# A change to a kernel

A Trainium2 kernel in Tile for eight cores. Each change is traced through the code before it is run; then its result is given, and at the end why.

## The inputs

From the reference program:

~~~python
kernel_name = 'mk_decoder_postln_d1_seqx_r4_aee5e3'
~~~

The reference program's inputs, by name, type and shape, before any split over the cores:

~~~text
x: bfloat16 [8, 256, 256]
ctx_1024: bfloat16 [8, 256, 256]
L0_attn_A_log: bfloat16 [256, 16]
L0_attn_W_B: bfloat16 [16, 256]
L0_attn_W_C: bfloat16 [256, 16]
L0_attn_D_skip: bfloat16 [256]
L0_attn_log_dt: bfloat16 [256]
L0_attn_W_in: bfloat16 [512, 256]
L0_attn_b_in: bfloat16 [512]
L0_attn_W_out: bfloat16 [256, 256]
L0_attn_b_out: bfloat16 [256]
L0_attn_ln_g: bfloat16 [256]
L0_attn_ln_b: bfloat16 [256]
L0_xattn_igate_w: bfloat16 [8, 768]
L0_xattn_igate_b: bfloat16 [8]
L0_xattn_fgate_w: bfloat16 [8, 768]
L0_xattn_fgate_b: bfloat16 [8]
L0_xattn_norm_w: bfloat16 [256]
L0_ffn_gate_w: bfloat16 [6, 256]
L0_ffn_gate_b: bfloat16 [6]
L0_ffn_ew1: bfloat16 [6, 256, 256]
L0_ffn_ew2: bfloat16 [6, 256, 256]
L0_ffn_ew3: bfloat16 [6, 256, 256]
L0_ffn_fc1: bfloat16 [256, 256]
L0_ffn_fc2: bfloat16 [256, 256]
L0_ffn_fc3: bfloat16 [256, 256]
~~~

## The kernel

This version passes the check below.

~~~python
import math
import numpy as np
import concourse.bass as bass
import concourse.tile as tile
from concourse import mybir
BF = mybir.dt.bfloat16
FH = mybir.dt.float16
F32 = mybir.dt.float32
ALU = mybir.AluOpType
AF = mybir.ActivationFunctionType
X = mybir.AxisListType.X
def input_shard_spec():
    b = (("core_a", "core_b", "hbm"), None, None)
    return {"x": b, "ctx_1024": b}
def _consts():
    import ml_dtypes
    p = np.arange(128)
    bf = ml_dtypes.bfloat16
    h16 = np.float16
    cat = lambda *a: np.concatenate([np.ascontiguousarray(x).view(np.uint16) for x in a], 1).view(bf)
    idn = (p[:, None] == p[None, :]).astype(np.float32)
    flip = ((p[:, None] // 32 == p[None, :] // 32) & (p[:, None] % 32 + p[None, :] % 32 == 31)).astype(h16)
    tau = np.concatenate([-8.0 * np.arange(32), -1.0 * np.arange(8)])[None, :].repeat(128, 0)
    dm = np.zeros((128, 4, 16))
    for g in range(4):
        dm[p, g, 4 * g + p // 32] = 1.0
    caus = (np.arange(32)[None, :] + p[:, None] % 32 >= 31).astype(h16)
    one = cat(idn.astype(bf), flip, tau.astype(bf), dm.reshape(128, 64).astype(bf), caus)
    up = (np.arange(256)[None, :] >= p[:, None]).astype(h16)
    neg = np.where(p[None, :] >= p[:, None], 0.0, -30000.0).astype(bf)
    hm = (p[:, None] // 32 == np.arange(4)[None, :]).astype(bf)
    two = cat(idn.astype(h16), -idn.astype(h16), up, neg, (2 * idn).astype(bf), hm)
    s8 = np.zeros((72, 1024))
    s8[64:72] = np.repeat(np.eye(8), 128, axis=1)
    s8[0:8] = -s8[64:72]
    s8[32:40] = -s8[64:72]
    s8 = s8.astype(bf)
    return one, two, s8
def kernel(tc, ins, outs):
    nc = tc.nc
    V, S, P, T = nc.vector, nc.scalar, nc.gpsimd, nc.tensor
    I = {k.replace("L0_", ""): v for k, v in ins.items()}
    scratch = nc.dram_tensor("toep_scratch", [32 + 16 * 256], FH)
    c1, c2, c3 = _consts()
    c1d, c2d, c3d = (nc.inline_tensor(c, f"kconst{i}") for i, c in enumerate((c1, c2, c3)))
    with tc.sbuf_pool(name="cst", bufs=1) as cp, tc.sbuf_pool(name="wrk", bufs=1) as wp, tc.sbuf_pool(
        name="rot", bufs=4
    ) as rp, tc.psum_pool(name="ps", bufs=5) as pp, tc.psum_pool(name="pf", bufs=2) as pf, tc.psum_pool(name="pj", bufs=1) as pj:
        def sb(shape, dt, name):
            return wp.tile(shape, dt, name=name)
        def ps(shape, dt, name):
            return pp.tile(shape, dt, name=name, tag="ps")
        def ps2(shape, dt, name):
            return pf.tile(shape, dt, name=name, tag="pf")
        with tc.manual_schedule():
            body(nc, tc, I, scratch, (c1d, c2d, c3d), cp, sb, rp, ps, ps2, pj, outs[0])
def body(nc, tc, I, scratch, cdram, cp, sb, rp, ps, ps2, pj, out):
    V, S, P, T = nc.vector, nc.scalar, nc.gpsimd, nc.tensor
    Q, A = nc.sync, nc.scalar
    def load(q, name, shape, src, dt=BF):
        t = cp.tile(shape, dt, name=name)
        q.dma_start(out=t[:], in_=src)
        return t
    def load_t(name, src):
        t = cp.tile([128, src.shape[1] // 128, src.shape[0]], BF, name=name)
        Q.dma_start_transpose(out=t[:], in_=src)
        return t
    tokv = lambda a: a[0, :, :].rearrange("(c p) d -> p c d", p=128)
    mat = lambda a: a[:, :].rearrange("(c p) d -> p c d", p=128)
    S.preload_act_table_set("natural_log_exp_and_others")
    alog = load(Q, "alog", [128, 2, 16], I["attn_A_log"][:, :].rearrange("(c p) s -> p c s", p=128))
    ldt = load(Q, "ldt", [128, 2], I["attn_log_dt"][:].rearrange("(c p) -> p c", p=128))
    x_sb = load(Q, "x_sb", [128, 2, 256], tokv(I["x"]))
    cst = load(Q, "cst", [128, 392], cdram[0][:, :])
    vec = cp.tile([5, 256], BF, name="vec")
    for i, n in enumerate(["attn_ln_g", "attn_ln_b", "attn_D_skip"]):
        P.dma_start(out=vec[i : i + 1, :], in_=I[n][:].unsqueeze(0))
    P.dma_start(out=vec[3:5, :], in_=I["attn_b_in"][:].rearrange("(r d) -> r d", r=2))
    winT = load_t("winT", I["attn_W_in"][:, :])
    wb = load(Q, "wb", [16, 256], I["attn_W_B"][:, :])
    cst2 = load(Q, "cst2", [128, 772], cdram[1][:, :])
    zpad = cp.tile([1, 32], FH, name="zpad")
    V.memset(zpad[:], 0.0)
    Q.dma_start(out=scratch[0:32].unsqueeze(0), in_=zpad[:])
    ctx = load(Q, "ctx", [128, 2, 256], tokv(I["ctx_1024"]))
    wc = load(Q, "wc", [128, 2, 16], I["attn_W_C"][:, :].rearrange("(c p) s -> p c s", p=128))
    order = [6, 0, 1, 2, 3, 4, 5]
    wS = [cp.tile([128, 2, 256], BF, name=f"wS{k}") for k in range(3)]
    wE = [cp.tile([128, 2, 1536], BF, name=f"wE{k}") for k in range(3)]
    def wT(e, k, dc, lo, n):
        return wS[k][:, dc, lo : lo + n] if e == 6 else wE[k][:, dc, 256 * e + lo : 256 * e + lo + n]
    idb = cst[:, 0:128]
    flp = cst[:, 128:256].bitcast(FH)
    tau = cst[:, 256:296]
    dmask = cst[:, 296:360].rearrange("p (g s) -> p g s", g=4)
    caus = cst[:, 360:392].bitcast(FH)
    idh = cst2[:, 0:128].bitcast(FH)
    idn = cst2[:, 128:256].bitcast(FH)
    upw = cst2[:, 256:512].bitcast(FH)
    neg = cst2[:, 512:640]
    two = cst2[:, 640:768]
    hmask = cst2[:, 768:772]
    def cpy(e, o, i):
        if e is S:
            S.copy(out=o, in_=i)
        else:
            e.tensor_copy(out=o, in_=i)
    jk = cp.tile([128, 512], BF, name="jk")
    V.memset(jk[:], 0.0)
    def ps3(shape, dt, name):
        return pj.tile(shape, dt, name=name, tag="pj")
    def warm(n):
        jp = ps3([128, 512], F32, "jp")
        for _ in range(n):
            T.matmul(jp[:], jk[:, 0:128], jk[:], start=True, stop=True)
    def ln_rs(mv, name):
        rs = sb([128, 2], F32, name + "_rs")
        S.activation(out=rs[:], in_=mv[:, :, 1], func=AF.Ln, bias=eps5[:])
        S.activation(out=rs[:], in_=rs[:], func=AF.Exp, scale=-0.5)
        return rs
    def ln_stat(mv, c, src, name):
        st = sb([128, 6], F32, f"{name}{c}_st")
        V.bn_stats(out=st[:], in_=src)
        return lambda: V.bn_aggr(out=mv[:, c, :], in_=st[:])
    def ln_stats(mv, srcs, name):
        for f in [ln_stat(mv, c, s, name) for c, s in enumerate(srcs)]:
            f()
    def ln_apply(o, src, mv, rs, c):
        V.tensor_scalar(out=o, in0=src, scalar1=mv[:, c, 0:1], scalar2=rs[:, c : c + 1], op0=ALU.subtract, op1=ALU.mult)
    eps5 = cp.tile([128, 1], F32, name="eps5")
    V.memset(eps5[:], 1e-5)
    ones16 = cp.tile([128, 16], F32, name="ones16")
    V.memset(ones16[:], 1.0 / 256)
    big = cp.tile([72, 256], BF, name="big")
    V.memset(big[:], 3e38)
    lg8 = cp.tile([128, 2, 8], F32, name="lg8")
    V.memset(lg8[:], -1e30)
    lnb = sb([128, 1], F32, "lnb")
    V.memset(lnb[:], 0.5 * math.log(32.0))
    ngs = cp.tile([128, 256], BF, name="ngs")
    V.memset(ngs[:], 0.0)
    V.memset(ngs[64:72, :], 1.0)
    sel = cp.tile([128, 8, 128], BF, name="sel")
    V.memset(sel[64:128], 0.0)
    nm = sb([128, 256], BF, "nm")
    V.memset(nm[:], 0.0)
    xmT = sb([128, 256], FH, "xmT")
    V.memset(xmT[:], 0.0)
    wcT = sb([128, 256], BF, "wcT")
    V.memset(wcT[:], 0.0)
    rt = [cp.tile([128, 4, 128], BF, name=f"rt{k}") for k in range(4)]
    avg = cp.tile([128, 128], BF, name="avg")
    V.memset(avg[:], 1.0 / 128)
    vaug = sb([128, 2, 8, 65], FH, "vaug")
    V.memset(vaug[:, :, :, 32], 1.0)
    onesb = cp.tile([128, 128], BF, name="onesb")
    V.memset(onesb[:], 1.0)
    warm(9)
    mv0 = sb([128, 2, 2], F32, "ln0_mv")
    lac = sb([128, 2, 17], F32, "lac")
    ela = sb([128, 2, 17], F32, "ela")
    earg = sb([128, 2, 16, 40], F32, "earg")
    pta = sb([128, 2, 16, 32], FH, "pta")
    ptb = sb([128, 2, 16, 8], FH, "ptb")
    V.tensor_scalar(out=lac[:, :, 16], in0=ldt[:], scalar1=math.log(1e-4), scalar2=0.0, op0=ALU.max, op1=ALU.min)
    V.scalar_tensor_tensor(out=lac[:, :, 0:16], in0=alog[:], scalar=30.0, in1=lac[:, :, 16:17].to_broadcast([128, 2, 16]), op0=ALU.min, op1=ALU.add)
    S.activation(out=ela[:], in_=lac[:], func=AF.Exp)
    V.tensor_scalar(out=ela[:, :, 0:16], in0=ela[:, :, 0:16], scalar1=-math.log(1e-8), scalar2=1e-8, op0=ALU.min, op1=ALU.max)
    for c in range(2):
        (V, P)[c].tensor_tensor(
            out=earg[:, c],
            in0=ela[:, c, 0:16].unsqueeze(2).to_broadcast([128, 16, 40]),
            in1=tau.unsqueeze(1).to_broadcast([128, 16, 40]),
            op=ALU.mult,
        )
    ln_stats(mv0, [x_sb[:, 0, :], x_sb[:, 1, :]], "ln0")
    S.activation(out=pta[:, 0], in_=earg[:, 0, :, 0:32], func=AF.Exp)
    S.activation(out=ptb[:, 0], in_=earg[:, 0, :, 32:40], func=AF.Exp)
    S.activation(out=pta[:, 1], in_=earg[:, 1, :, 0:32], func=AF.Exp)
    S.activation(out=ptb[:, 1], in_=earg[:, 1, :, 32:40], func=AF.Exp)
    wps = ps([128, 2, 16], BF, "wps")
    for c in range(2):
        T.transpose(wps[:, c, :], wb[:, c * 128 : c * 128 + 128], idb[0:16, 0:16])
    wbT = sb([128, 2, 16], BF, "wbT")
    V.tensor_copy(out=wbT[:], in_=wps[:])
    aps_ = ps([128, 4, 4, 8], F32, "aps")
    for c in range(2):
        for g in range(4):
            T.matmul(aps_[:, g], pta[:, c, 4 * g : 4 * g + 4, :], ptb[:, c, 4 * g : 4 * g + 4, :], start=c == 0 and g == 0, stop=c == 1, skip_group_check=True)
    a_sb = sb([128, 4, 8], FH, "a_sb")
    for s in range(4):
        r = slice(32 * s, 32 * s + 32)
        V.tensor_scalar(out=a_sb[r], in0=aps_[r, :, s, :], scalar1=1.0 / 256, scalar2=None, op0=ALU.mult)
    Q.dma_start(out=bass.AP(scratch, 32, [[8, 128], [1024, 4], [1, 8]]), in_=a_sb[:])
    ctxT = load_t("ctxT", I["ctx_1024"][0, :, :])
    gw = cp.tile([16, 768], BF, name="gw")
    Q.dma_start(out=gw[0:8, :], in_=I["xattn_igate_w"][:, :])
    Q.dma_start(out=gw[8:16, :], in_=I["xattn_fgate_w"][:, :])
    toep = cp.tile([128, 4, 256], FH, name="toep")
    for s in range(4):
        Q.dma_start(out=toep[32 * s : 32 * s + 32], in_=bass.AP(scratch, 256 * s + 1, [[1, 32], [1024, 4], [1, 256]]))
    woutT = load_t("woutT", I["attn_W_out"][:, :])
    wout = load(Q, "wout", [128, 2, 256], mat(I["attn_W_out"]))
    xT = load_t("xT", I["x"][0, :, :])
    mgw = load(Q, "mgw", [6, 256], I["ffn_gate_w"][:, :])
    mgb = load(Q, "mgb", [128, 6], I["ffn_gate_b"][:].partition_broadcast(128))
    for k in range(3):
        Q.dma_start_transpose(out=wS[k][:], in_=I[f"ffn_fc{k + 1}"][:, :])
    for k in range(3):
        Q.dma_start_transpose(out=wE[k][:], in_=I[f"ffn_ew{(1, 3, 2)[k]}"][:, :, :].rearrange("e i d -> (e i) d"))
    vps = ps([128, 2, 6], BF, "vps")
    for c in range(2):
        T.transpose(vps[:, c, 0:5], vec[:, c * 128 : c * 128 + 128], idb[0:5, 0:5])
    vc = sb([128, 2, 5], F32, "vcols")
    V.tensor_copy(out=vc[:], in_=vps[:, :, 0:5])
    LG, LB, DSK, BI0, BI1 = range(5)
    rs0 = ln_rs(mv0, "ln0")
    xh = sb([128, 2, 256], FH, "xh")
    for c in range(2):
        ln_apply(xh[:, c, :], x_sb[:, c, :], mv0, rs0, c)
    dd = sb([128, 2, 128], FH, "dd")
    for c in range(2):
        P.tensor_scalar(out=dd[:, c, :], in0=idh, scalar1=vc[:, c, DSK : DSK + 1], scalar2=None, op0=ALU.mult)
    vec2 = load(P, "vec2", [128, 2], I["attn_b_out"][:].rearrange("(c p) -> p c", p=128))
    xps = ps([128, 2, 256], FH, "xps")
    for c in range(2):
        for dc in range(2):
            T.transpose(xps[:, dc, c * 128 : c * 128 + 128], xh[:, c, dc * 128 : dc * 128 + 128], flp)
    xnT = sb([128, 2, 256], FH, "xnT")
    for dc in range(2):
        V.tensor_scalar(out=xnT[:, dc, :], in0=xps[:, dc, :], scalar1=vc[:, dc, LG : LG + 1], scalar2=vc[:, dc, LB : LB + 1], op0=ALU.mult, op1=ALU.add)
    xpT = sb([128, 2, 256], FH, "xpT")
    zT = sb([128, 2, 256], FH, "zT")
    xpr = sb([128, 2, 8, 4, 32], FH, "xpr")
    def proj(m):
        q = ps([128, 2, 256], F32, f"xz{m}")
        for ec in range(2):
            for dc in range(2):
                T.matmul(q[:, ec, :], winT[:, dc, 256 * m + ec * 128 : 256 * m + ec * 128 + 128], xnT[:, dc, :], start=dc == 0, stop=dc == 1)
        return q
    q = proj(0)
    b = vc[:, :, BI0 : BI0 + 1]
    V.tensor_scalar(out=xpT[:, 0, :], in0=q[:, 0, :], scalar1=b[:, 0], scalar2=None, op0=ALU.add)
    S.activation(out=xpT[:, 1, :], in_=q[:, 1, :], func=AF.Identity, bias=b[:, 1])
    S.preload_act_table_set("silu_and_others")
    for dc in range(2):
        V.tensor_copy(out=xpr[:, dc], in_=xpT[:, dc, :].rearrange("p (j t) -> p j t", j=8).unsqueeze(2).to_broadcast([128, 8, 4, 32]))
    mis = ps([128, 256], BF, "mis")
    for c in range(2):
        T.transpose(mis[0:16, c * 128 : c * 128 + 128], wc[:, c, :], idb)
    gwT = sb([128, 6, 16], BF, "gwT")
    dps = ps([16, 1], F32, "dps")
    for c in range(2):
        T.matmul(dps[:], ones16[:], ela[:, c, 16:17], start=c == 0, stop=c == 1)
    warm(1)
    V.tensor_copy(out=wcT[0:16, :], in_=mis[0:16, 0:256])
    dtm = sb([16, 1], F32, "dtm")
    V.tensor_copy(out=dtm[:], in_=dps[:])
    bps = ps([128, 8, 16], F32, "bps")
    for j in range(8):
        for dc in range(2):
            T.matmul(bps[:, j, :], xpr[:, dc, j], wbT[:, dc, :], start=dc == 0, stop=dc == 1)
    q = proj(1)
    bm = sb([128, 8, 4, 16], FH, "bm")
    for k in range(2):
        js = slice(4 * k, 4 * k + 4)
        V.tensor_tensor(
            out=bm[:, js], in0=bps[:, js, :].unsqueeze(2).to_broadcast([128, 4, 4, 16]),
            in1=dmask.unsqueeze(1).to_broadcast([128, 4, 4, 16]), op=ALU.mult)
    V.tensor_tensor(out=toep[:, :, 0:32], in0=toep[:, :, 0:32], in1=caus.unsqueeze(1).to_broadcast([128, 4, 32]), op=ALU.mult)
    for ec in range(2):
        S.activation(out=zT[:, ec, :], in_=q[:, ec, :], func=AF.Silu, bias=vc[:, ec, BI1 : BI1 + 1])
    S.preload_act_table_set("natural_log_exp_and_others")
    yp = ps([128, 2, 256], F32, "yp")
    for dc in range(2):
        T.matmul(yp[:, dc, :], dd[:, dc, :], xpT[:, dc, :], start=dc == 0, stop=False, skip_group_check=True)
    gwp = ps2([128, 96], BF, "gwp")
    for k in range(6):
        T.transpose(gwp[:, 16 * k : 16 + 16 * k], gw[:, k * 128 : k * 128 + 128], idb[0:16, 0:16])
    V.tensor_copy(out=gwT[:], in_=gwp[:].rearrange("p (k g) -> p k g", k=6))
    gwT2 = sb([128, 2, 16], BF, "gwT2")
    V.tensor_scalar(out=gwT2[:], in0=gwT[:, 0:2, :], scalar1=2.0, scalar2=None, op0=ALU.mult)
    vsum = sb([128, 2, 8], F32, "vsum")
    V.tensor_reduce(out=vsum[:], in_=ctx[:].rearrange("p c (h e) -> p c h e", h=8), axis=X, op=ALU.add)
    V.tensor_scalar(out=vsum[:], in0=vsum[:], scalar1=1.0 / 32, scalar2=None, op0=ALU.mult)
    bout = load(P, "bout", [128, 256], I["attn_b_out"][:].partition_broadcast(128))
    nw = load(P, "nw", [128, 256], I["xattn_norm_w"][:].partition_broadcast(128))
    gbias = cp.tile([128, 16], BF, name="gbias")
    P.dma_start(out=gbias[:, 0:8], in_=I["xattn_igate_b"][:].partition_broadcast(128))
    P.dma_start(out=gbias[:, 8:16], in_=I["xattn_fgate_b"][:].partition_broadcast(128))
    P.dma_start(out=sel[0:72].rearrange("p h t -> p (h t)"), in_=cdram[2][:, :])
    kTm = sb([128, 2, 4, 256], BF, "kTm")
    for dc in range(2):
        P.tensor_tensor(
            out=kTm[:, dc],
            in0=ctxT[:, dc, :].unsqueeze(1).to_broadcast([128, 4, 256]),
            in1=hmask.unsqueeze(2).to_broadcast([128, 4, 256]),
            op=ALU.mult,
        )
    xm = ps([16, 256], F32, "xm")
    for j in range(8):
        w = 256 - 32 * j
        for g in range(4):
            T.matmul(xm[:, 32 * j : 256], bm[:, j, g, :], toep[:, g, 0:w], start=j == 0 and g == 0, stop=j == 7 and g == 3, skip_group_check=True)
    for c in range(2):
        P.tensor_tensor(
            out=vaug[:, c, :, 0:32],
            in0=ctx[:, c, :].rearrange("p (h e) -> p h e", h=8),
            in1=vsum[:, c, :].unsqueeze(2).to_broadcast([128, 8, 32]),
            op=ALU.subtract,
        )
    for c in range(2):
        P.tensor_tensor(out=vaug[:, c, :, 33:65], in0=vaug[:, c, :, 0:32], in1=nw[:].rearrange("p (h e) -> p h e", h=8), op=ALU.mult)
    for k in range(4):
        P.tensor_copy(out=rt[k][0:64], in_=sel[0:64, 4 * (k % 2) : 4 * (k % 2) + 4, :])
        P.memset(rt[k][64:128], 0.0)
    gxp = ps2([128, 5, 16], F32, "gxp")
    gx = sb([128, 2, 16], FH, "gx")
    sw_g = sb([128, 16], F32, "sw_g")
    cg = sb([128, 2, 16], F32, "cg")
    rev = lambda a: a.rearrange("p (c t) -> p c t", c=8)[:, :, ::-1]
    fwd = lambda a: a.rearrange("p (c t) -> p c t", c=8)
    V.tensor_scalar(out=rev(xmT[0:16, :]), in0=fwd(xm[:]), scalar1=dtm[:, 0:1], scalar2=None, op0=ALU.mult)
    for ec in range(2):
        for oc in range(2):
            T.matmul(gxp[:, ec, :], wout[:, oc, ec * 128 : ec * 128 + 128], gwT[:, oc, :], start=oc == 0, stop=oc == 1)
    for oc in range(2):
        T.matmul(gxp[:, 2, :], onesb[:], gwT[:, oc, :], start=oc == 0, stop=oc == 1)
    for c in range(2):
        for k in range(4):
            T.matmul(gxp[:, 3 + c, :], ctxT[:, k % 2, c * 128 : c * 128 + 128], gwT[:, 2 + k, :], start=k == 0, stop=k == 3)
    for dc in range(2):
        T.matmul(yp[:, dc, :], wcT[:, dc * 128 : dc * 128 + 128], xmT[:], start=False, stop=True, skip_group_check=True)
    hp = ps([128, 2, 256], F32, "hp")
    for c in range(2):
        T.matmul(hp[:, c, :], two, x_sb[:, c, :], start=c == 0, stop=False, skip_group_check=True)
        T.matmul(hp[:, c, :], avg[:], bout[:], start=False, stop=False, skip_group_check=True)
    V.tensor_copy(out=gx[:], in_=gxp[:, 0:2, :])
    V.tensor_scalar(out=sw_g[:], in0=gxp[:, 2, :], scalar1=-1.0, scalar2=None, op0=ALU.mult)
    V.tensor_tensor(out=cg[:], in0=gxp[:, 3:5, :], in1=gbias[:].unsqueeze(1).to_broadcast([128, 2, 16]), op=ALU.add)
    yz = sb([128, 2, 256], FH, "yz")
    for dc in range(2):
        V.tensor_tensor(out=rev(yz[:, dc, :]), in0=fwd(yp[:, dc, :]), in1=fwd(zT[:, dc, :]), op=ALU.mult)
    x1h = sb([128, 2, 256], FH, "x1h")
    mv1 = sb([128, 2, 2], F32, "ln1_mv")
    hg = ps([128, 2, 16], F32, "hg")
    for c in range(2):
        for dc in range(2):
            T.matmul(hg[:, c, :], xT[:, dc, c * 128 : c * 128 + 128], gwT2[:, dc, :], start=c == 0 and dc == 0, stop=False, skip_group_check=True)
            T.matmul(hg[:, c, :], vec2[:, dc : dc + 1].to_broadcast([128, 128]), gwT[:, dc, :], start=False, stop=False, skip_group_check=True)
    for dc in range(2):
        for c in range(2):
            T.matmul(hp[:, c, :], yz[:, dc, c * 128 : c * 128 + 128], woutT[:, dc, :], start=False, stop=dc == 1, skip_group_check=True)
    for dc in range(2):
        for c in range(2):
            T.matmul(hg[:, c, :], yz[:, dc, c * 128 : c * 128 + 128], gx[:, dc, :], start=False, stop=dc == 1, skip_group_check=True)
    ln_stats(mv1, [hp[:, 0, :], hp[:, 1, :]], "ln1")
    rs1 = ln_rs(mv1, "ln1")
    warm(4)
    ga = sb([128, 2, 16], F32, "ga")
    gu = sb([128, 2, 16], F32, "gu")
    for c in range(2):
        V.scalar_tensor_tensor(out=gu[:, c, :], in0=sw_g[:], scalar=mv1[:, c, 0:1], in1=hg[:, c, :], op0=ALU.mult, op1=ALU.add)
    for c in range(2):
        V.scalar_tensor_tensor(out=ga[:, c, :], in0=gu[:, c, :], scalar=rs1[:, c : c + 1], in1=cg[:, c, :], op0=ALU.mult, op1=ALU.add)
    fa = sb([128, 2, 8], F32, "fa")
    V.scalar_tensor_tensor(out=fa[:], in0=ga[:, :, 8:16], scalar=-1.0, in1=ga[:, :, 8:16], op0=ALU.mult, op1=ALU.max)
    nb1 = sb([128, 1], F32, "nb1")
    V.scalar_tensor_tensor(out=nb1[:], in0=mv1[:, 1, 0:1], scalar=-1.0, in1=rs1[:, 1:2], op0=ALU.mult, op1=ALU.mult)
    i16 = sb([128, 2, 8], FH, "i16")
    V.tensor_copy(out=i16[:], in_=ga[:, :, 0:8])
    ln_apply(x1h[:, 0, :], hp[:, 0, :], mv1, rs1, 0)
    S.activation(out=fa[:], in_=fa[:], func=AF.Exp, scale=-1.0)
    S.activation(out=fa[:], in_=fa[:], func=AF.Ln, bias=1.0)
    S.activation(out=x1h[:, 1, :], in_=hp[:, 1, :], func=AF.Identity, scale=rs1[:, 1:2], bias=nb1[:])
    lf = sb([128, 2, 8], FH, "lf")
    V.scalar_tensor_tensor(out=lf[:], in0=ga[:, :, 8:16], scalar=0.0, in1=fa[:], op0=ALU.min, op1=ALU.subtract)
    gtps = [ps([72, 256], F32, "gtp0"), ps([8, 256], F32, "gtp1")]
    for gtp in (gtps[0][64:72, :], gtps[1][:]):
        T.matmul(gtp[:, 0:128], i16[:, 0, :], idn, start=True, stop=False, skip_group_check=True)
        T.matmul(gtp[:, 128:256], i16[:, 1, :], idn, start=False, stop=False, skip_group_check=True)
    qT = sb([128, 2, 256], FH, "qT")
    qps = [ps2([128, 256], FH, f"qps{dc}") for dc in range(2)]
    for c in (1, 0):
        for dc in range(2):
            T.transpose(qps[dc][:, c * 128 : c * 128 + 128], x1h[:, c, dc * 128 : dc * 128 + 128], idh)
    for gtp in (gtps[0][64:72, :], gtps[1][:]):
        T.matmul(gtp[:, 0:256], lf[:, 0, :], upw, start=False, stop=False, skip_group_check=True)
        T.matmul(gtp[:, 128:256], lf[:, 1, :], upw[:, 0:128], start=False, stop=True, skip_group_check=True)
    S.copy(out=ngs[0:8, :], in_=gtps[1][:])
    S.copy(out=qT[:, 0, :], in_=qps[0][:])
    S.copy(out=qT[:, 1, :], in_=qps[1][:])
    def scan(k):
        ts = slice(128 * k, 128 * k + 128)
        V.tensor_tensor_scan(out=nm[64:72, ts], data0=gtps[0][64:72, ts], data1=big[64:72, ts], initial=nm[64:72, 127:128] if k else 3e38, op0=ALU.min, op1=ALU.min)
    def blocks(k, es):
        for half, e in enumerate(es):
            e.tensor_tensor(
                out=rt[2 * k + half][64:72], in0=nm[64:72, 128 * k : 128 * k + 128].unsqueeze(1).to_broadcast([8, 4, 128]),
                in1=sel[64:72, 4 * half : 4 * half + 4, :], op=ALU.mult)
    def low(k):
        ts = slice(128 * k, 128 * k + 128)
        V.tensor_tensor(out=ngs[32:40, ts], in0=gtps[1][:, ts], in1=ngs[0:8, ts], op=ALU.subtract)
    scan(0)
    low(0)
    blocks(0, (V, V))
    scan(1)
    low(1)
    blocks(1, (V, P))
    UN = [(0, 0, 0), (4, 0, 0), (0, 0, 1), (0, 1, 1), (4, 0, 1), (4, 1, 1)]
    kps, dps_, Cs = {}, {}, {}
    def pre(u, pool=None):
        h0, jc, tc_ = UN[u]
        kp = kps[u] = (pool or ps)([128, 4, 128], F32, f"kp{u}")
        for i in range(4):
            h = h0 + i
            T.matmul(kp[:, i, :], kTm[:, h // 4, h % 4, jc * 128 : jc * 128 + 128], qT[:, h // 4, tc_ * 128 : tc_ * 128 + 128], start=True, stop=True)
    def mask(u):
        h0, jc, tc_ = UN[u]
        dps_[u] = ps([128, 4, 128], F32, f"dp{u}")
        if jc == tc_:
            T.matmul(dps_[u][:], idb, neg.unsqueeze(1).to_broadcast([128, 4, 128]), start=True, stop=False, skip_group_check=True)
    def main(u):
        h0, jc, tc_ = UN[u]
        T.matmul(dps_[u][:], ngs[:, jc * 128 : jc * 128 + 128], rt[2 * tc_ + h0 // 4][:], start=jc != tc_, stop=True, skip_group_check=True)
    def fin(u, e=V):
        D = rp.tile([128, 4, 128], FH, name="D", tag="D")
        S.activation(out=D[:], in_=dps_[u][:], func=AF.Exp)
        C = Cs[u] = sb([128, 4, 128], FH, f"C{u}")
        e.tensor_tensor(out=C[:], in0=kps[u][:], in1=D[:], op=ALU.mult)
    def evac(u):
        k = sb([128, 4, 128], F32, f"ks{u}")
        S.copy(out=k[:], in_=kps[u][:])
        kps[u] = k
    fq = ps3([128, 2, 8], F32, "fq")
    T.matmul(fq[:, 0, :], upw[:, 0:128], lf[:, 0, :], start=True, stop=True)
    T.matmul(fq[:, 1, :], upw[:, 0:128], lf[:, 1, :], start=True, stop=False)
    T.matmul(fq[:, 1, :], upw[:, 128:256], lf[:, 0, :], start=False, stop=True)
    fcum = sb([128, 2, 8], F32, "fcum")
    S.copy(out=fcum[:], in_=fq[:])
    mask(0)
    mask(1)
    pre(0)
    warm(1)
    main(0)
    pre(1, ps2)
    main(1)
    fin(0)
    mnp = ps2([128, 2, 128], BF, "mnp")
    for c in range(2):
        T.transpose(mnp[:, c, :], nm[:, c * 128 : c * 128 + 128], idb)
    nfl = sb([128, 2, 8], F32, "nfl")
    V.tensor_tensor(out=nfl[:], in0=mnp[:, :, 64:72], in1=fcum[:], op=ALU.subtract)
    pre(2)
    mask(2)
    main(2)
    fin(1)
    pre(3)
    mask(3)
    main(3)
    fin(2)
    S.activation(out=nfl[:], in_=nfl[:], func=AF.Exp, bias=lnb[:])
    eps_n = 1e-6 * math.sqrt(32.0)
    x2h = sb([128, 2, 256], FH, "x2h")
    mv2 = sb([128, 2, 2], F32, "ln2_mv")
    rs2 = sb([128, 2], F32, "ln2_rs")
    hT, na, co_, hw_ = {}, {}, {}, {}
    def hmm(c, half, pool):
        H = hT[c, half] = pool([128, 4, 65], F32, f"hT{c}{half}")
        for i in range(4):
            h = half * 4 + i
            if c == 0:
                T.matmul(H[:, i, :], Cs[half][:, i, :], vaug[:, 0, h, :], start=True, stop=True)
            else:
                T.matmul(H[:, i, :], Cs[2 + 2 * half][:, i, :], vaug[:, 0, h, :], start=True, stop=False)
                T.matmul(H[:, i, :], Cs[3 + 2 * half][:, i, :], vaug[:, 1, h, :], start=False, stop=True)
    def n1(c, half):
        if half == 0:
            na[c] = sb([128, 8], F32, f"na{c}"), sb([128, 8, 32], F32, f"sq{c}"), sb([128, 8], F32, f"ssq{c}")
        a, sq, ssq = na[c]
        H = hT[c, half]
        hs = slice(4 * half, 4 * half + 4)
        S.activation(out=sq[:, hs, :], in_=H[:, :, 0:32], func=AF.Square)
    def n1b(c, half):
        a, sq, ssq = na[c]
        H = hT[c, half]
        hs = slice(4 * half, 4 * half + 4)
        V.tensor_tensor(out=a[:, hs], in0=H[:, :, 32], in1=nfl[:, c, hs], op=ALU.max)
        V.scalar_tensor_tensor(out=a[:, hs], in0=H[:, :, 32], scalar=-1.0, in1=a[:, hs], op0=ALU.mult, op1=ALU.max)
    def n1c(c, half):
        a, sq, ssq = na[c]
        hs = slice(4 * half, 4 * half + 4)
        V.tensor_reduce(out=ssq[:, hs], in_=sq[:, hs, :], axis=X, op=ALU.add)
    def n2a(c):
        a, sq, ssq = na[c]
        P.tensor_scalar(out=a[:], in0=a[:], scalar1=eps_n, scalar2=None, op0=ALU.add)
        P.tensor_tensor(out=a[:], in0=a[:], in1=a[:], op=ALU.mult)
    def n2b(c, part=None):
        a, sq, ssq = na[c]
        if part != 1:
            co_[c] = sb([128, 8], F32, f"co{c}")
            V.scalar_tensor_tensor(out=co_[c][:], in0=a[:], scalar=32e-5, in1=ssq[:], op0=ALU.mult, op1=ALU.add)
            if part == 0:
                return
        co = co_[c]
        S.activation(out=co[:], in_=co[:], func=AF.Ln, scale=1.0 / 32)
        S.activation(out=co[:], in_=co[:], func=AF.Exp, scale=-0.5)
    def n3a(c):
        hw = hw_[c] = sb([128, 8, 32], F32, f"hw{c}")
        for half in range(2):
            hs = slice(4 * half, 4 * half + 4)
            V.tensor_tensor(out=hw[:, hs, :], in0=hT[c, half][:, :, 33:65], in1=co_[c][:, hs].unsqueeze(2).to_broadcast([128, 4, 32]), op=ALU.mult)
    def n3b(c):
        hw = hw_[c]
        V.tensor_tensor(out=hw[:], in0=hw[:], in1=x1h[:, c, :].rearrange("p (h e) -> p h e", h=8), op=ALU.add)
    def n3c(c):
        return ln_stat(mv2, c, hw_[c][:].rearrange("p h e -> p (h e)"), "ln2")
    def n4a(c):
        S.activation(out=rs2[:, c : c + 1], in_=mv2[:, c, 1:2], func=AF.Ln, bias=eps5[:])
        S.activation(out=rs2[:, c : c + 1], in_=rs2[:, c : c + 1], func=AF.Exp, scale=-0.5)
    def n4b(c):
        ln_apply(x2h[:, c, :], hw_[c][:].rearrange("p h e -> p (h e)"), mv2, rs2, c)
    x2T = sb([128, 2, 2, 128], FH, "x2T")
    ge = sb([128, 2, 6], BF, "ge")
    gbc = sb([128, 2, 6, 128], BF, "gbc")
    sg = sb([128, 2, 6], F32, "sg")
    sr = sb([128, 2, 6], F32, "sr")
    st = sb([128, 2, 6], F32, "st")
    top = sb([128, 2, 8], F32, "top")
    mk = sb([128, 2, 6], F32, "mk")
    sw = sb([128, 2], F32, "sw")
    lps_ = {}
    def x2t(c, e):
        xp = ps3([128, 2, 128], FH, f"x2p{c}")
        for dc in range(2):
            T.transpose(xp[:, dc, :], x2h[:, c, dc * 128 : dc * 128 + 128], idh)
        cpy(e, x2T[:, c], xp[:])
    def logits(c):
        lps = ps2([128, 6], F32, f"lps{c}")
        for dc in range(2):
            T.matmul(lps[:], x2T[:, c, dc, :], mgT[:, dc, :], start=dc == 0, stop=dc == 1)
        V.tensor_tensor(out=lg8[:, c, 0:6], in0=lps[:], in1=mgb[:], op=ALU.add)
    def router1(c):
        l = lg8[:, c, 0:6]
        if c == 0:
            V.tensor_scalar(out=sg[:, c], in0=l, scalar1=-80.0, scalar2=-1.0, op0=ALU.max, op1=ALU.mult)
            S.activation(out=sg[:, c], in_=sg[:, c], func=AF.Exp)
            V.max(out=top[:, c, :], in_=lg8[:, c, :])
            V.tensor_scalar(out=mk[:, c], in0=l, scalar1=top[:, c, 1:2], scalar2=None, op0=ALU.is_ge)
        else:
            S.activation(out=st[:, c], in_=l, func=AF.Tanh, scale=0.5)
            S.activation(out=sg[:, c], in_=l, func=AF.Silu)
            V.max(out=top[:, c, :], in_=lg8[:, c, :])
            V.tensor_scalar(out=sr[:, c], in0=l, scalar1=-1.0, scalar2=None, op0=ALU.min)
            V.tensor_scalar(out=mk[:, c], in0=l, scalar1=top[:, c, 1:2], scalar2=None, op0=ALU.is_ge)
            V.reciprocal(out=sr[:, c], in_=sr[:, c])
    def router1b(c):
        if c == 0:
            V.tensor_scalar(out=sg[:, c], in0=sg[:, c], scalar1=1.0, scalar2=None, op0=ALU.add)
            yield
            V.reciprocal(out=sg[:, c], in_=sg[:, c])
        else:
            V.tensor_scalar(out=st[:, c], in0=st[:, c], scalar1=0.5, scalar2=0.5, op0=ALU.mult, op1=ALU.add)
            V.tensor_tensor(out=sg[:, c], in0=sg[:, c], in1=sr[:, c], op=ALU.mult)
            yield
            V.tensor_tensor(out=sg[:, c], in0=sg[:, c], in1=st[:, c], op=ALU.max)
        yield
        V.tensor_tensor(out=mk[:, c], in0=mk[:, c], in1=sg[:, c], op=ALU.mult)
        yield
        V.tensor_reduce(out=sw[:, c : c + 1], in_=mk[:, c], axis=X, op=ALU.add)
        yield
        V.tensor_scalar(out=sw[:, c : c + 1], in0=sw[:, c : c + 1], scalar1=1e-8, scalar2=None, op0=ALU.add)
        yield
        V.reciprocal(out=sw[:, c : c + 1], in_=sw[:, c : c + 1])
        yield
        V.tensor_scalar(out=ge[:, c], in0=mk[:, c], scalar1=sw[:, c : c + 1], scalar2=None, op0=ALU.mult)
    gbp = {}
    def router2m(c):
        for k in range(2):
            es = range(4 * k, min(4 * k + 4, 6))
            gb = gbp[c, k] = (ps2, ps3)[k]([128, len(es), 128], F32, f"gb{c}{k}")
            for i, e in enumerate(es):
                T.matmul(gb[:, i, :], ge[:, c, e : e + 1].to_broadcast([128, 128]), idb, start=i == 0, stop=i == len(es) - 1, skip_group_check=True)
    def router2e(c):
        for k in range(2):
            S.copy(out=gbc[:, c, 4 * k : 4 + 2 * k, :], in_=gbp[c, k][:])
    yo, hh, hms = {}, {}, {}
    def up(c, n):
        e = order[n]
        h = hh[c, n] = ps([128, 2, 2, 128], F32, f"h_{c}_{e}")
        for k in range(2):
            for ic in range(2):
                for dc in range(2):
                    T.matmul(h[:, k, ic, :], wT(e, k, dc, ic * 128, 128), x2T[:, c, dc, :], start=dc == 0, stop=dc == 1)
    gated = {}
    def act_a(c, n):
        e = order[n]
        sl = rp.tile([128, 2, 128], BF, name="sl", tag="sl")
        S.activation(out=sl[:], in_=hh[c, n][:, 0], func=AF.Silu)
        if e < 6:
            sg_ = rp.tile([128, 2, 128], BF, name="sg_", tag="sg_")
            (P if n % 3 == 2 else V).tensor_tensor(out=sg_[:], in0=sl[:], in1=gbc[:, c, e, :].unsqueeze(1).to_broadcast([128, 2, 128]), op=ALU.mult)
            sl = sg_
        h3 = rp.tile([128, 2, 128], BF, name="h3", tag="h3")
        S.copy(out=h3[:], in_=hh[c, n][:, 1])
        gated[c, n] = sl, h3
    def act_b(c, n):
        hm = hms[c, n] = rp.tile([128, 2, 128], BF, name="hm", tag="hm")
        V.tensor_tensor(out=hm[:], in0=gated[c, n][0][:], in1=gated[c, n][1][:], op=ALU.mult)
    def down(c, n):
        e = order[n]
        if n == 0:
            yo[c] = ps2([128, 256], F32, f"yo{c}")
            T.matmul(yo[c][:], idh, x2h[:, c, :], start=True, stop=False)
        for ic in range(2):
            T.matmul(yo[c][:], hms[c, n][:, ic, :], wT(e, 2, ic, 0, 256), start=False, stop=n == 6 and ic == 1)
    o_sb = [sb([128, 256], BF, f"o_sb{c}") for c in range(2)]
    mv3 = sb([128, 2, 2], F32, "ln3_mv")
    rs3 = sb([128, 2], F32, "ln3_rs")
    I32 = mybir.dt.int32
    def newton(var, name):
        nv, ny, nt = (sb([128, 1], F32, name + k) for k in "vyt")
        V.tensor_scalar(out=nv[:], in0=var, scalar1=1e-5, scalar2=None, op0=ALU.add)
        yield ny
        V.tensor_scalar(out=nt[:].bitcast(I32), in0=nv[:].bitcast(I32), scalar1=1, scalar2=None, op0=ALU.arith_shift_right)
        yield
        V.tensor_scalar(out=ny[:].bitcast(I32), in0=nt[:].bitcast(I32), scalar1=-1, scalar2=0x5F3759DF, op0=ALU.mult, op1=ALU.add)
        for _ in range(2):
            yield
            V.scalar_tensor_tensor(out=nt[:], in0=ny[:], scalar=nv[:], in1=ny[:], op0=ALU.mult, op1=ALU.mult)
            yield
            V.tensor_scalar(out=nt[:], in0=nt[:], scalar1=-0.5, scalar2=1.5, op0=ALU.mult, op1=ALU.add)
            yield
            V.tensor_tensor(out=ny[:], in0=ny[:], in1=nt[:], op=ALU.mult)
    def out_(c):
        ln_stat(mv3, c, yo[c][:], "ln3")()
        S.preload_act_table_set("natural_log_exp_and_others")
        S.activation(out=rs3[:, c : c + 1], in_=mv3[:, c, 1:2], func=AF.Ln, bias=eps5[:])
        S.activation(out=rs3[:, c : c + 1], in_=rs3[:, c : c + 1], func=AF.Exp, scale=-0.5)
        ln_apply(o_sb[c][:], yo[c][:], mv3, rs3, c)
    def step(g, n=1):
        for _ in range(n):
            next(g, None)
    hmm(0, 0, ps2)
    n1(0, 0)
    n1b(0, 0)
    pre(4)
    mask(4)
    main(4)
    hmm(0, 1, ps2)
    fin(3)
    n1(0, 1)
    n1c(0, 0)
    n1b(0, 1)
    pre(5)
    mask(5)
    main(5)
    n2a(0)
    fin(4)
    n1c(0, 1)
    warm(2)
    n2b(0, 0)
    hmm(1, 0, ps)
    fin(5)
    n2b(0, 1)
    n3a(0)
    n1(1, 0)
    n3b(0)
    n1b(1, 0)
    f = n3c(0)
    n1c(1, 0)
    f()
    warm(2)
    hmm(1, 1, ps)
    mps = ps2([128, 2, 6], BF, "mps")
    for c in range(2):
        T.transpose(mps[:, c, :], mgw[:, c * 128 : c * 128 + 128], idb[0:6, 0:6])
    mgT = sb([128, 2, 6], BF, "mgT")
    warm(4)
    n1(1, 1)
    n4a(0)
    S.copy(out=mgT[:], in_=mps[:])
    n1b(1, 1)
    n4b(0)
    n1c(1, 1)
    n2a(1)
    n2b(1)
    x2t(0, V)
    logits(0)
    router1(0)
    S.preload_act_table_set("silu_and_others")
    r0 = router1b(0)
    up(0, 0)
    n3a(1)
    step(r0)
    n3b(1)
    step(r0)
    f = n3c(1)
    step(r0)
    f()
    step(r0)
    nw1 = newton(mv2[:, 1, 1:2], "nw1")
    y1 = next(nw1)
    step(r0)
    step(nw1)
    step(r0)
    step(nw1)
    step(r0)
    step(nw1)
    up(0, 1)
    act_a(0, 0)
    up(0, 2)
    warm(5)
    step(nw1, 2)
    router2m(0)
    router2e(0)
    up(0, 3)
    act_b(0, 0)
    step(nw1, 20)
    V.tensor_scalar(out=x2h[:, 1, :], in0=hw_[1][:].rearrange("p h e -> p (h e)"), scalar1=mv2[:, 1, 0:1], scalar2=y1[:], op0=ALU.subtract, op1=ALU.mult)
    act_a(0, 1)
    up(0, 4)
    up(0, 5)
    x2t(1, S)
    act_a(0, 2)
    act_b(0, 1)
    logits(1)
    router1(1)
    bg = [router1b(1)]
    def back(m):
        for _ in range(m):
            for g in list(bg):
                if next(g, 0) == 0:
                    bg.remove(g)
    every = cp.tile([128, 2, 8, 256], BF, name="every")
    def send(cc, c):
        cc.remote_dma_broadcast_einops(every[:, c], o_sb[c][:], remote_sem=cc.sems[c], repeat="R p f -> S p R f")
    def store(cc, c):
        cc.wait_inc(cc.sems[c], 16, acquire=[every[:, c]])
        Q.dma_start(out=out[:, 128 * c : 128 * c + 128, :].rearrange("r p d -> p r d"), in_=every[:, c])
    with tc.collective(replica_groups=[list(range(8))], shared_outs=[every[:, c] for c in range(2)], sems=2) as cc:
        seq = [(c, n) for c in range(2) for n in range(7)]
        down(0, 0)
        for k, (c, n) in enumerate(seq):
            if 0 < k < 12:
                act_a(*seq[k + 2])
            back(1)
            if k == 5:
                router2e(1)
            if 0 < k < 13:
                act_b(*seq[k + 1])
            if k > 0:
                back(2 if k > 6 else 1)
            if 1 < k < 10:
                up(*seq[k + 4])
            if k:
                down(c, n)
            if k == 3:
                back(9)
                router2m(1)
            if k == 6:
                ln_stat(mv3, 0, yo[0][:], "ln3")()
                g = newton(mv3[:, 0, 1:2], "nw3")
                y3 = next(g)
                bg.append(g)
            if k == 9:
                back(9)
                nb3 = sb([128, 1], F32, "nb3")
                V.scalar_tensor_tensor(out=nb3[:], in0=mv3[:, 0, 0:1], scalar=-1.0, in1=y3[:], op0=ALU.mult, op1=ALU.mult)
            if k == 11:
                S.activation(out=o_sb[0][:], in_=yo[0][:], func=AF.Identity, scale=y3[:], bias=nb3[:])
        send(cc, 0)
        out_(1)
        send(cc, 1)
        store(cc, 0)
        store(cc, 1)
    return
~~~

## The check

Each version is built for the chip and then run in the instruction-level simulator with its race detector on. The run must end, and the outputs must be finite and agree with the reference within bounds. A version can fail by a data race, a semaphore race, a deadlock, NaN or inf, wrong values, a read of memory that it has not written, or a refusal by the build. The simulator fills memory that was never written with NaN and refuses most reads of bytes that still belong to an earlier tile. Tile gives a tile its slot at its first write; tiles of one tag take their slots in the order in which the code first writes them, while other ready work may be reordered; a deadlock over slots is found when the kernel is built.

## Change 1, to the kernel above

~~~diff
--- before.py
+++ after.py
@@ -221,11 +221,13 @@
     dd = sb([128, 2, 128], FH, "dd")
     for c in range(2):
         P.tensor_scalar(out=dd[:, c, :], in0=idh, scalar1=vc[:, c, DSK : DSK + 1], scalar2=None, op0=ALU.mult)
+    warm(2)
     vec2 = load(P, "vec2", [128, 2], I["attn_b_out"][:].rearrange("(c p) -> p c", p=128))
     xps = ps([128, 2, 256], FH, "xps")
     for c in range(2):
         for dc in range(2):
             T.transpose(xps[:, dc, c * 128 : c * 128 + 128], xh[:, c, dc * 128 : dc * 128 + 128], flp)
+    warm(1)
     xnT = sb([128, 2, 256], FH, "xnT")
     for dc in range(2):
         V.tensor_scalar(out=xnT[:, dc, :], in0=xps[:, dc, :], scalar1=vc[:, dc, LG : LG + 1], scalar2=vc[:, dc, LB : LB + 1], op0=ALU.mult, op1=ALU.add)
@@ -252,7 +254,7 @@
     dps = ps([16, 1], F32, "dps")
     for c in range(2):
         T.matmul(dps[:], ones16[:], ela[:, c, 16:17], start=c == 0, stop=c == 1)
-    warm(1)
+    warm(2)
     V.tensor_copy(out=wcT[0:16, :], in_=mis[0:16, 0:256])
     dtm = sb([16, 1], F32, "dtm")
     V.tensor_copy(out=dtm[:], in_=dps[:])
@@ -356,7 +358,7 @@
             T.matmul(hg[:, c, :], yz[:, dc, c * 128 : c * 128 + 128], gx[:, dc, :], start=False, stop=dc == 1, skip_group_check=True)
     ln_stats(mv1, [hp[:, 0, :], hp[:, 1, :]], "ln1")
     rs1 = ln_rs(mv1, "ln1")
-    warm(4)
+    warm(6)
     ga = sb([128, 2, 16], F32, "ga")
     gu = sb([128, 2, 16], F32, "gu")
     for c in range(2):
@@ -372,7 +374,6 @@
     ln_apply(x1h[:, 0, :], hp[:, 0, :], mv1, rs1, 0)
     S.activation(out=fa[:], in_=fa[:], func=AF.Exp, scale=-1.0)
     S.activation(out=fa[:], in_=fa[:], func=AF.Ln, bias=1.0)
-    S.activation(out=x1h[:, 1, :], in_=hp[:, 1, :], func=AF.Identity, scale=rs1[:, 1:2], bias=nb1[:])
     lf = sb([128, 2, 8], FH, "lf")
     V.scalar_tensor_tensor(out=lf[:], in0=ga[:, :, 8:16], scalar=0.0, in1=fa[:], op0=ALU.min, op1=ALU.subtract)
     gtps = [ps([72, 256], F32, "gtp0"), ps([8, 256], F32, "gtp1")]
@@ -380,14 +381,15 @@
         T.matmul(gtp[:, 0:128], i16[:, 0, :], idn, start=True, stop=False, skip_group_check=True)
         T.matmul(gtp[:, 128:256], i16[:, 1, :], idn, start=False, stop=False, skip_group_check=True)
     qT = sb([128, 2, 256], FH, "qT")
+    for gtp in (gtps[0][64:72, :], gtps[1][:]):
+        T.matmul(gtp[:, 0:256], lf[:, 0, :], upw, start=False, stop=False, skip_group_check=True)
+        T.matmul(gtp[:, 128:256], lf[:, 1, :], upw[:, 0:128], start=False, stop=True, skip_group_check=True)
+    S.copy(out=ngs[0:8, :], in_=gtps[1][:])
+    S.activation(out=x1h[:, 1, :], in_=hp[:, 1, :], func=AF.Identity, scale=rs1[:, 1:2], bias=nb1[:])
     qps = [ps2([128, 256], FH, f"qps{dc}") for dc in range(2)]
     for c in (1, 0):
         for dc in range(2):
             T.transpose(qps[dc][:, c * 128 : c * 128 + 128], x1h[:, c, dc * 128 : dc * 128 + 128], idh)
-    for gtp in (gtps[0][64:72, :], gtps[1][:]):
-        T.matmul(gtp[:, 0:256], lf[:, 0, :], upw, start=False, stop=False, skip_group_check=True)
-        T.matmul(gtp[:, 128:256], lf[:, 1, :], upw[:, 0:128], start=False, stop=True, skip_group_check=True)
-    S.copy(out=ngs[0:8, :], in_=gtps[1][:])
     S.copy(out=qT[:, 0, :], in_=qps[0][:])
     S.copy(out=qT[:, 1, :], in_=qps[1][:])
     def scan(k):
~~~

### Trace

1. The hunks in order.
 - Hunk 1: `warm(2)` after the `dd` loop and `warm(1)` after the `xps` transposes. Each makes a `jp` tile (tag `pj`, one PSUM bank) and reads `jk`.
 - Hunk 2: `warm(1)` becomes `warm(2)` after the `dps` matmuls. Same tag.
 - Hunk 3: `warm(4)` becomes `warm(6)` after `rs1`. Same tag.
 - Hunks 4 and 5: on ScalarE, `S.activation(out=x1h[:, 1, :] ...)` moves from after the `fa` Ln to after `S.copy(out=ngs[0:8, :] ...)`. On TensorE, the four `lf` matmuls move ahead of the four `qps` transposes. Buffers: `hp`, `gtp0`, `gtp1` (tag `ps`), `qps0`, `qps1` (tag `pf`), `x1h`, `ngs`, `qT`.

2. The added warm matmuls. `T.matmul(jp[:], jk[:, 0:128], jk[:], start=True, stop=True)` has a 128x128 stationary and a 128x512 moving bf16 operand, and an fp32 output of 512 x 4 = 2048 bytes, one whole bank. That is the largest legal output per the Trainium skill's PSUM page. `jk` is filled by `V.memset(jk[:], 0.0)` before `warm(9)` and never rewritten, so every read finds written bytes.

3. Slots of `pj`, bufs=1. First writes in order: jp(9), jp(2), jp(1), jp(2), jp(6), then `fq`. Does any jp hold the bank? Its only accessors are its own matmuls, so each is released when those finish, and none waits for later work. `fq` comes next and is read by `S.copy(out=fcum[:] ...)`; the `warm(1)` before `main(0)` follows that copy in code. No cycle.

4. Neighbours of the added matmuls on TensorE. Does a `start=True` in `warm` clear another group's bits? It clears only its own bank, and `pj` has a bank apart from the `ps` and `pf` tiles. `warm(1)` after `xps` follows four complete transposes; `warm(2)` after `dps` follows its closed group; `warm(6)` follows the final `hg` matmuls. No accumulating group is open in that bank while they run: `fq` takes it only after they finish.

5. ScalarE and TensorE order after hunk 5, as a chain. TensorE: i16 matmuls, lf matmuls, transposes for c=1 then c=0. ScalarE: fa Exp, fa Ln, ngs copy, x1h[1], two qT copies. VectorE: ga, fa, nb1, i16, x1h[0], lf, scan(0). Can they wait in a ring? The lf matmuls need `lf` (VectorE), which needs fa Ln (ScalarE), ahead of the ngs copy. The ngs copy needs `gtps[1]` closed by the lf matmuls. x1h[1] needs only hp, rs1 and nb1. The transposes need x1h[1]; the qT copies need the transposes. Every arrow points forward.

6. Does the later read of `hp` starve the `ps` tag (five slots)? Recent first writes: bps, xz1, yp, xm, hp, hg, gtp0, gtp1, then dp0, dp1, kp0. At gtp0 and gtp1 the live tiles are hp and, at worst, hg; hg ends with `gu`. Besides theirs, the slots are those of xz1 (read by zT), xm (read by xmT) and yp (read by yz), all finished without the moved line: enough for gtp0, gtp1 and dp0. dp1 and kp0 need those of hg and hp, and `mask(1)` stands after the moved activation, whose own inputs do not depend on dp1. No wait on a later instruction.

7. The `pf` tag: gwp, gxp, qps0, qps1, kp1, mnp. The transposes remain the first writes of qps0 and qps1; gwp is released by the gwT copy and gxp by gx, sw_g and cg. Order within the tag is unchanged.

8. The accumulation in gtp. gtp0 uses partitions 64:72, gtp1 0:8, in different tiles and so banks. For each, `start=True` on columns 0:128, then `start=False` on 128:256, then lf over 0:256 and 128:256. Removing the transposes from between does not alter the order, so the sums are identical.

9. Banks shared by two engines. VectorE `ln_apply(x1h[:, 0, :], hp[:, 0, :] ...)` and the ScalarE read of `hp[:, 1, :]` touch one bank. The Trainium skill's PSUM page counts read against read as a collision, but Tile orders same-tensor bank accesses by two engines; here lf follows that ln_apply on VectorE and the ngs copy depends on lf. `low` reads gtps[1] after the ngs copy through `ngs[0:8, ts]`. Closed.

10. Later readers of x1h[1]: the transposes and `n3b(1)`, both after it in code. Identity takes `rs1` and `nb1` as pointers, both written; no table preload lies between old and new places.

11. Weighing: the riskiest access is x1h[1]'s late read of hp, which could have held one of the slots that dp1 and kp0 need; the activation precedes `mask(1)` and needs nothing from them. No fault is met; the forecast is a pass.

Verdict before the run: it passes the check (chance of passing: 95 in 100).

### Result

The version passed the check.

## Why change 1 passed

A near version produced NaN or inf:

~~~text
concourse.bass_interp.WorkerFailure: Worker process crashed during simulation: 1 (exit code 1), 2 (exit code 1), 3 (exit code 1), 4 (exit code 1), 5 (exit code 1), 6 (exit code 1), 7 (exit code 1), 8 (exit code 1)
Worker 1 raised bass_rust.NonfiniteError: qps0_509 has 16384 nan elements, 50%
(The other workers' errors are in this exception's `raised`, and on stderr.)
~~~

From that version to this one:

~~~diff
--- before.py
+++ after.py
@@ -385,10 +385,10 @@
         T.matmul(gtp[:, 0:256], lf[:, 0, :], upw, start=False, stop=False, skip_group_check=True)
         T.matmul(gtp[:, 128:256], lf[:, 1, :], upw[:, 0:128], start=False, stop=True, skip_group_check=True)
+    S.copy(out=ngs[0:8, :], in_=gtps[1][:])
+    S.activation(out=x1h[:, 1, :], in_=hp[:, 1, :], func=AF.Identity, scale=rs1[:, 1:2], bias=nb1[:])
     qps = [ps2([128, 256], FH, f"qps{dc}") for dc in range(2)]
     for c in (1, 0):
         for dc in range(2):
             T.transpose(qps[dc][:, c * 128 : c * 128 + 128], x1h[:, c, dc * 128 : dc * 128 + 128], idh)
-    S.copy(out=ngs[0:8, :], in_=gtps[1][:])
-    S.activation(out=x1h[:, 1, :], in_=hp[:, 1, :], func=AF.Identity, scale=rs1[:, 1:2], bias=nb1[:])
     S.copy(out=qT[:, 0, :], in_=qps[0][:])
     S.copy(out=qT[:, 1, :], in_=qps[1][:])
~~~

The place most easily broken is the read of `x1h[:, 1, :]`. Only `S.activation(out=x1h[:, 1, :], in_=hp[:, 1, :], ...)` fills that half, and the `c = 1` pass of `T.transpose(qps[dc][...], x1h[:, c, ...], idh)` reads it first. Dependencies follow code order, so the write must stand above the transposes. The change moves it down past the `lf` matmuls and the `ngs` copy, yet keeps it above the `qps` loop.

The near version had the same two ScalarE lines below the loop. Its message, `qps0_509 has 16384 nan elements, 50%`, fits exactly: `qps0` is 128 x 256 = 32768 elements, and the `c = 1` columns are 128 x 128 = 16384. The check's NaN filling of unwritten memory marks that half; the `c = 0` half comes from `ln_apply(x1h[:, 0, :], ...)`, which stands earlier. The deciding rule is the check's statement on unwritten memory, with the code order.

The later move opens nothing else. `hp` keeps its slot until the activation, and the fifth `ps` tile after it, `dp1`, is first written in `mask(1)`, further down. The added `warm` matmuls write only the `pj` bank and read `jk`, set by memset.

The trace in hindsight. The forecast was right. Step 10 decided it: "the transposes and n3b(1), both after it in code" is the order that the near version broke, and step 5 draws the same arrow. The orders of first writes in steps 3, 6 and 7 recount correctly. Step 11 ranks the late `hp` read against `dp1` as riskiest, while the near run shows the more fragile point to be the transposes' read of `x1h`. The pass settles, in the build and in the simulator, that neither the slots nor the added `warm` calls block; it settles nothing about a chip.

To carry over. When the only write of half a tile is moved later in a Tile kernel, check that it still stands above the first line that reads that half, then check which later tile takes the slot of the buffer it reads.
